# Later issue of the pair-sum matmuls on the tensor queue, with the step schedule around the batch-group boundary and the final tail moved to suit

A Trainium2 kernel in raw Bass, reviewed for correctness before it was run.

## The reference

~~~python
import numpy as np
import jax
import jax.numpy as jnp
def _softmax(x, axis=-1):
    return jax.nn.softmax(x, axis=axis)
def _gelu(x):
    return jax.nn.gelu(x, approximate=True)
def _silu(x):
    return jax.nn.silu(x)
def _sigmoid(x):
    return jax.nn.sigmoid(x)
def _layernorm(x, axis=-1, eps=1e-05):
    m = jnp.mean(x, axis=axis, keepdims=True)
    v = jnp.var(x, axis=axis, keepdims=True)
    return (x - m) / jnp.sqrt(v + eps)
def _scatter_add(tgt, idx, src, axis=0):
    return tgt.at[idx].add(src)
def _segment_sum(src, seg, n):
    return jax.ops.segment_sum(src, seg, n)
kernel_name = 'mk_dlrm_tower_d1_rec_r8_250044'
def setup_inputs(seed: int=0):
    np.random.seed(seed)
    _w = jnp.asarray
    def _rec_inputs():
        import jax
        import jax.numpy as jnp
        _tk = jax.random.key(seed)
        dense_ctx = jax.random.normal(jax.random.fold_in(_tk, 190), (2048, 16), jnp.float32)
        ids = jnp.stack([jax.random.randint(jax.random.fold_in(_tk, 200 + f), (2048,), 0, v, jnp.int32) for f, v in enumerate([1250, 1250, 12500, 12500, 1000, 1250, 1000, 125000, 125000, 1250, 12500, 1000, 125000, 1250, 125000, 12500, 125000, 1000, 1250, 12500, 1000, 1250, 1250, 1000, 1250, 1250, 12500, 1000, 125000, 12500, 12500, 1000, 1250, 1000, 1250, 1000, 12500, 1000, 1250, 12500])], axis=1)
        tbl_0 = 0.05 * jax.random.normal(jax.random.fold_in(_tk, 500 + 0), (1250, 32), jnp.float32)
        tbl_1 = 0.05 * jax.random.normal(jax.random.fold_in(_tk, 500 + 1), (1250, 32), jnp.float32)
        tbl_2 = 0.05 * jax.random.normal(jax.random.fold_in(_tk, 500 + 2), (12500, 32), jnp.float32)
        tbl_3 = 0.05 * jax.random.normal(jax.random.fold_in(_tk, 500 + 3), (12500, 32), jnp.float32)
        tbl_4 = 0.05 * jax.random.normal(jax.random.fold_in(_tk, 500 + 4), (1000, 32), jnp.float32)
        tbl_5 = 0.05 * jax.random.normal(jax.random.fold_in(_tk, 500 + 5), (1250, 32), jnp.float32)
        tbl_6 = 0.05 * jax.random.normal(jax.random.fold_in(_tk, 500 + 6), (1000, 32), jnp.float32)
        tbl_7 = 0.05 * jax.random.normal(jax.random.fold_in(_tk, 500 + 7), (125000, 32), jnp.float32)
        tbl_8 = 0.05 * jax.random.normal(jax.random.fold_in(_tk, 500 + 8), (125000, 32), jnp.float32)
        tbl_9 = 0.05 * jax.random.normal(jax.random.fold_in(_tk, 500 + 9), (1250, 32), jnp.float32)
        tbl_10 = 0.05 * jax.random.normal(jax.random.fold_in(_tk, 500 + 10), (12500, 32), jnp.float32)
        tbl_11 = 0.05 * jax.random.normal(jax.random.fold_in(_tk, 500 + 11), (1000, 32), jnp.float32)
        tbl_12 = 0.05 * jax.random.normal(jax.random.fold_in(_tk, 500 + 12), (125000, 32), jnp.float32)
        tbl_13 = 0.05 * jax.random.normal(jax.random.fold_in(_tk, 500 + 13), (1250, 32), jnp.float32)
        tbl_14 = 0.05 * jax.random.normal(jax.random.fold_in(_tk, 500 + 14), (125000, 32), jnp.float32)
        tbl_15 = 0.05 * jax.random.normal(jax.random.fold_in(_tk, 500 + 15), (12500, 32), jnp.float32)
        tbl_16 = 0.05 * jax.random.normal(jax.random.fold_in(_tk, 500 + 16), (125000, 32), jnp.float32)
        tbl_17 = 0.05 * jax.random.normal(jax.random.fold_in(_tk, 500 + 17), (1000, 32), jnp.float32)
        tbl_18 = 0.05 * jax.random.normal(jax.random.fold_in(_tk, 500 + 18), (1250, 32), jnp.float32)
        tbl_19 = 0.05 * jax.random.normal(jax.random.fold_in(_tk, 500 + 19), (12500, 32), jnp.float32)
        tbl_20 = 0.05 * jax.random.normal(jax.random.fold_in(_tk, 500 + 20), (1000, 32), jnp.float32)
        tbl_21 = 0.05 * jax.random.normal(jax.random.fold_in(_tk, 500 + 21), (1250, 32), jnp.float32)
        tbl_22 = 0.05 * jax.random.normal(jax.random.fold_in(_tk, 500 + 22), (1250, 32), jnp.float32)
        tbl_23 = 0.05 * jax.random.normal(jax.random.fold_in(_tk, 500 + 23), (1000, 32), jnp.float32)
        tbl_24 = 0.05 * jax.random.normal(jax.random.fold_in(_tk, 500 + 24), (1250, 32), jnp.float32)
        tbl_25 = 0.05 * jax.random.normal(jax.random.fold_in(_tk, 500 + 25), (1250, 32), jnp.float32)
        tbl_26 = 0.05 * jax.random.normal(jax.random.fold_in(_tk, 500 + 26), (12500, 32), jnp.float32)
        tbl_27 = 0.05 * jax.random.normal(jax.random.fold_in(_tk, 500 + 27), (1000, 32), jnp.float32)
        tbl_28 = 0.05 * jax.random.normal(jax.random.fold_in(_tk, 500 + 28), (125000, 32), jnp.float32)
        tbl_29 = 0.05 * jax.random.normal(jax.random.fold_in(_tk, 500 + 29), (12500, 32), jnp.float32)
        tbl_30 = 0.05 * jax.random.normal(jax.random.fold_in(_tk, 500 + 30), (12500, 32), jnp.float32)
        tbl_31 = 0.05 * jax.random.normal(jax.random.fold_in(_tk, 500 + 31), (1000, 32), jnp.float32)
        tbl_32 = 0.05 * jax.random.normal(jax.random.fold_in(_tk, 500 + 32), (1250, 32), jnp.float32)
        tbl_33 = 0.05 * jax.random.normal(jax.random.fold_in(_tk, 500 + 33), (1000, 32), jnp.float32)
        tbl_34 = 0.05 * jax.random.normal(jax.random.fold_in(_tk, 500 + 34), (1250, 32), jnp.float32)
        tbl_35 = 0.05 * jax.random.normal(jax.random.fold_in(_tk, 500 + 35), (1000, 32), jnp.float32)
        tbl_36 = 0.05 * jax.random.normal(jax.random.fold_in(_tk, 500 + 36), (12500, 32), jnp.float32)
        tbl_37 = 0.05 * jax.random.normal(jax.random.fold_in(_tk, 500 + 37), (1000, 32), jnp.float32)
        tbl_38 = 0.05 * jax.random.normal(jax.random.fold_in(_tk, 500 + 38), (1250, 32), jnp.float32)
        tbl_39 = 0.05 * jax.random.normal(jax.random.fold_in(_tk, 500 + 39), (12500, 32), jnp.float32)
        _rk = jax.random.fold_in(_tk, 7)
        W_top1 = 0.0354441 * jax.random.normal(jax.random.fold_in(_tk, 801), (796, 512), jnp.float32)
        W_top2 = 0.0441942 * jax.random.normal(jax.random.fold_in(_tk, 802), (512, 256), jnp.float32)
        W_top3 = 0.0625 * jax.random.normal(jax.random.fold_in(_tk, 803), (256, 1), jnp.float32)
        b_top1 = jnp.zeros((512,), jnp.float32)
        b_top2 = jnp.zeros((256,), jnp.float32)
        return (dense_ctx, ids, tbl_0, tbl_1, tbl_2, tbl_3, tbl_4, tbl_5, tbl_6, tbl_7, tbl_8, tbl_9, tbl_10, tbl_11, tbl_12, tbl_13, tbl_14, tbl_15, tbl_16, tbl_17, tbl_18, tbl_19, tbl_20, tbl_21, tbl_22, tbl_23, tbl_24, tbl_25, tbl_26, tbl_27, tbl_28, tbl_29, tbl_30, tbl_31, tbl_32, tbl_33, tbl_34, tbl_35, tbl_36, tbl_37, tbl_38, tbl_39, W_top1, b_top1, W_top2, b_top2, W_top3)
    dense_ctx, ids, tbl_0, tbl_1, tbl_2, tbl_3, tbl_4, tbl_5, tbl_6, tbl_7, tbl_8, tbl_9, tbl_10, tbl_11, tbl_12, tbl_13, tbl_14, tbl_15, tbl_16, tbl_17, tbl_18, tbl_19, tbl_20, tbl_21, tbl_22, tbl_23, tbl_24, tbl_25, tbl_26, tbl_27, tbl_28, tbl_29, tbl_30, tbl_31, tbl_32, tbl_33, tbl_34, tbl_35, tbl_36, tbl_37, tbl_38, tbl_39, W_top1, b_top1, W_top2, b_top2, W_top3 = _rec_inputs()
    def _L0_rec_setup():
        import jax, jax.numpy as jnp
        import numpy as np
        NUM_FIELDS = 40
        _I_IDX, _J_IDX = np.triu_indices(NUM_FIELDS, k=1)
        key = jax.random.key(seed)
        k1, k2 = jax.random.split(key)
        batch, num_fields, embed_dim = (1024, NUM_FIELDS, 32)
        num_interactions = num_fields * (num_fields - 1) // 2
        embeddings = jax.random.normal(k1, (batch, num_fields, embed_dim), dtype=jnp.float32)
        W = jax.random.normal(k2, (num_interactions, embed_dim, embed_dim), dtype=jnp.float32)
        return {'embeddings': embeddings, 'W': W}
    _L0_rec_all = _L0_rec_setup()
    _L0_rec_in = {k: v for k, v in _L0_rec_all.items() if k in ('W',)}
    del _L0_rec_all
    return {'dense_ctx': dense_ctx, 'ids': ids, 'tbl_0': tbl_0, 'tbl_1': tbl_1, 'tbl_2': tbl_2, 'tbl_3': tbl_3, 'tbl_4': tbl_4, 'tbl_5': tbl_5, 'tbl_6': tbl_6, 'tbl_7': tbl_7, 'tbl_8': tbl_8, 'tbl_9': tbl_9, 'tbl_10': tbl_10, 'tbl_11': tbl_11, 'tbl_12': tbl_12, 'tbl_13': tbl_13, 'tbl_14': tbl_14, 'tbl_15': tbl_15, 'tbl_16': tbl_16, 'tbl_17': tbl_17, 'tbl_18': tbl_18, 'tbl_19': tbl_19, 'tbl_20': tbl_20, 'tbl_21': tbl_21, 'tbl_22': tbl_22, 'tbl_23': tbl_23, 'tbl_24': tbl_24, 'tbl_25': tbl_25, 'tbl_26': tbl_26, 'tbl_27': tbl_27, 'tbl_28': tbl_28, 'tbl_29': tbl_29, 'tbl_30': tbl_30, 'tbl_31': tbl_31, 'tbl_32': tbl_32, 'tbl_33': tbl_33, 'tbl_34': tbl_34, 'tbl_35': tbl_35, 'tbl_36': tbl_36, 'tbl_37': tbl_37, 'tbl_38': tbl_38, 'tbl_39': tbl_39, 'W_top1': W_top1, 'b_top1': b_top1, 'W_top2': W_top2, 'b_top2': b_top2, 'W_top3': W_top3, 'L0_rec_W': _L0_rec_in['W']}
def reference(dense_ctx, ids, tbl_0, tbl_1, tbl_2, tbl_3, tbl_4, tbl_5, tbl_6, tbl_7, tbl_8, tbl_9, tbl_10, tbl_11, tbl_12, tbl_13, tbl_14, tbl_15, tbl_16, tbl_17, tbl_18, tbl_19, tbl_20, tbl_21, tbl_22, tbl_23, tbl_24, tbl_25, tbl_26, tbl_27, tbl_28, tbl_29, tbl_30, tbl_31, tbl_32, tbl_33, tbl_34, tbl_35, tbl_36, tbl_37, tbl_38, tbl_39, W_top1, b_top1, W_top2, b_top2, W_top3, L0_rec_W):
    import jax
    import jax.numpy as jnp
    def _L0_rec_ref(embeddings, W):
        import jax, jax.numpy as jnp
        import numpy as np
        NUM_FIELDS = 40
        _I_IDX, _J_IDX = np.triu_indices(NUM_FIELDS, k=1)
        vi = embeddings[:, _I_IDX, :]
        vj = embeddings[:, _J_IDX, :]
        return jnp.einsum('bke,kef,bkf->bk', vi, W, vj)
    e = jnp.stack([tbl_0[ids[:, 0]], tbl_1[ids[:, 1]], tbl_2[ids[:, 2]], tbl_3[ids[:, 3]], tbl_4[ids[:, 4]], tbl_5[ids[:, 5]], tbl_6[ids[:, 6]], tbl_7[ids[:, 7]], tbl_8[ids[:, 8]], tbl_9[ids[:, 9]], tbl_10[ids[:, 10]], tbl_11[ids[:, 11]], tbl_12[ids[:, 12]], tbl_13[ids[:, 13]], tbl_14[ids[:, 14]], tbl_15[ids[:, 15]], tbl_16[ids[:, 16]], tbl_17[ids[:, 17]], tbl_18[ids[:, 18]], tbl_19[ids[:, 19]], tbl_20[ids[:, 20]], tbl_21[ids[:, 21]], tbl_22[ids[:, 22]], tbl_23[ids[:, 23]], tbl_24[ids[:, 24]], tbl_25[ids[:, 25]], tbl_26[ids[:, 26]], tbl_27[ids[:, 27]], tbl_28[ids[:, 28]], tbl_29[ids[:, 29]], tbl_30[ids[:, 30]], tbl_31[ids[:, 31]], tbl_32[ids[:, 32]], tbl_33[ids[:, 33]], tbl_34[ids[:, 34]], tbl_35[ids[:, 35]], tbl_36[ids[:, 36]], tbl_37[ids[:, 37]], tbl_38[ids[:, 38]], tbl_39[ids[:, 39]]], axis=1)
    z = _L0_rec_ref(e, L0_rec_W)
    z = z.reshape(z.shape[0], -1)
    h = jnp.concatenate([z, dense_ctx], axis=1)
    h = jnp.maximum(h @ W_top1 + b_top1, 0.0)
    h = jnp.maximum(h @ W_top2 + b_top2, 0.0)
    y = h @ W_top3
    return y
_drawn_inputs = setup_inputs
def setup_inputs(seed=0):
    import zlib
    import numpy as np
    out = dict(_drawn_inputs(seed))
    spreads = {'b_top1': (0.0, 0.1), 'b_top2': (0.0, 0.1)}
    factors = {}
    for name, (base, spread) in spreads.items():
        noise = np.random.default_rng([zlib.crc32(name.encode()), seed]).standard_normal(out[name].shape)
        drawn = base * np.exp(spread * noise) if base else spread * noise
        out[name] = jnp.asarray(drawn.astype(out[name].dtype))
    for name, factor in factors.items():
        out[name] = (out[name] * factor).astype(out[name].dtype)
    return out
~~~

## The kernel before

This version passed the check below.

~~~python
from contextlib import ExitStack
import concourse.bass as bass
from concourse import mybir
F32 = mybir.dt.float32
F32R = mybir.dt.float32r
I32 = mybir.dt.int32
U32 = mybir.dt.uint32
ALU = mybir.AluOpType
ACT = mybir.ActivationFunctionType
P = 128
BATCH, FIELDS, E, DENSE = 2048, 40, 32, 16
H1, H2 = 512, 256
B = 512
GROUPS = BATCH // B
ROW_TILES = B // P
FPC = P // E
CHUNKS = FIELDS // FPC
def first_field(c, c_i):
    return 1 if c_i == c else 0
UNITS = [(c, jj, c_i) for c in range(CHUNKS) for c_i in range(c + 1) for jj in range(first_field(c, c_i), FPC)]
N_UNITS = len(UNITS)
PAIRS = []
for _c in range(CHUNKS):
    for _ci in range(_c + 1):
        _n = UNITS.index((_c, first_field(_c, _ci), _ci))
        _left = FPC - first_field(_c, _ci)
        while _left:
            PAIRS.append((_n, min(2, _left)))
            _n, _left = _n + PAIRS[-1][1], _left - PAIRS[-1][1]
N_PAIRS = len(PAIRS)
SLOTS = 3
Z_UNITS = P // FPC
TILE_PAIRS = [[]]
for _p, (_n, _count) in enumerate(PAIRS):
    if sum(PAIRS[q][1] for q in TILE_PAIRS[-1]) + _count > Z_UNITS:
        TILE_PAIRS.append([])
    TILE_PAIRS[-1].append(_p)
Z_TILES = len(TILE_PAIRS)
Z_LAST = Z_TILES - 1
TILE_STARTS = [tile[0] for tile in TILE_PAIRS]
TILE_ENDS = [tile[-1] for tile in TILE_PAIRS]
def z_place(n):
    t = sum(PAIRS[p][0] <= n for p in TILE_STARTS) - 1
    quads = 3 if t == Z_LAST else 4
    pos, quad = divmod(n - PAIRS[TILE_STARTS[t]][0], quads)
    assert pos < E // FPC
    return t, quad, pos
GATHER_SLOTS = 5
TURNS = CHUNKS // GATHER_SLOTS
SLOT_GATHERS = 16 * ROW_TILES * FPC
TURN_IDS = GATHER_SLOTS * FPC * ROW_TILES
EARLY = 5
EARLY_PAIRS = EARLY * (EARLY + 1)
FILLS = FPC + 1
def pair_slot(p):
    return p % N_PAIRS % SLOTS
def pair_before(p):
    return next(q for q in range(p - 1, p - N_PAIRS, -1) if pair_slot(q) == pair_slot(p))
W_COLS = N_UNITS * P
W_PIECES = 10
PIECE = W_COLS // W_PIECES
STAGES = 3
TURN_SPREAD = 12
SPLIT_LEAD = 3
N_M1, N_M2 = H1 // P, H2 // P
def group_steps(last):
    end = N_PAIRS + (0 if last else EARLY_PAIRS)
    after = {p: [] for p in range(end)}
    def spread(steps, first, end):
        for k, step in enumerate(steps):
            after[first + k * (end - first) // len(steps)].append(step)
    def split_and_turn(c, split_at, first, end):
        after[split_at].append(("split", c))
        spread([("turn", c, f) for f in range(FILLS)], first, end)
    for c in range(EARLY + 1, CHUNKS):
        first, end_turn = c * (c - 1), c * (c + 1)
        begin = max(first, end_turn - TURN_SPREAD)
        split_and_turn(c, max(first, begin - SPLIT_LEAD), begin, end_turn)
    steps = []
    if last:
        spread([("layer1", 0, t) for t in range(Z_LAST)], N_PAIRS - 14, N_PAIRS)
        for p in range(EARLY_PAIRS, N_PAIRS):
            steps += [("multiply", p)] + ([("add", p - 2)]) + after[p]
        return (steps + [("layer1", 1, 0), ("layer1", 1, 1), ("add", N_PAIRS - 2), ("layer1", 1, 2), ("add", N_PAIRS - 1)]
                + [("layer1", 1, t) for t in range(3, Z_LAST)] + [("layer1", 2, t) for t in range(Z_LAST)]
                + [("layer1", m, Z_LAST) for m in range(3)] + [("layer1", 3, t) for t in range(Z_TILES)]
                + [("layer2", m, k) for k in range(N_M1) for m in range(N_M2)] + [("layer3",)])
    q = N_PAIRS
    split_and_turn(CHUNKS, q - 18, q - 16, q - 9)
    spread([("layer1", 0, t) for t in range(Z_LAST)], q - 7, q)
    after[q + 1].append(("layer1", 0, Z_LAST))
    split_and_turn(CHUNKS + 1, q, q + 1, q + 2)
    split_and_turn(CHUNKS + 2, q + 2, q + 2, q + 5)
    spread([("layer1", 1, t) for t in range(Z_TILES)], q + 5, q + 9)
    split_and_turn(CHUNKS + 3, q + 7, q + 9, q + 11)
    spread([("layer1", 2, t) for t in range(Z_TILES)], q + 11, q + 15)
    spread([("layer1", 3, t) for t in range(Z_TILES)], q + 15, q + 18)
    split_and_turn(CHUNKS + 4, q + 16, q + 18, q + 20)
    spread([("layer2", m, k) for m in range(N_M2) for k in range(N_M1)], q + 20, q + 25)
    split_and_turn(CHUNKS + 5, q + 23, q + 25, q + 30)
    for p in range(EARLY_PAIRS, end):
        steps += [("multiply", p), ("add", p - 2)] + after[p]
    return steps + [("layer3",)]
def bank_uses(steps):
    return [s for s in steps if s[0] in ("turn", "layer3") or s[0] == "layer1" and s[2] == Z_LAST
            or s[0] == "layer2" and s[2] == N_M1 - 1]
LOOP_STEPS = group_steps(False)
LAST_STEPS = group_steps(True)
LOOP_USES = bank_uses(LOOP_STEPS)
USES = len(LOOP_USES)
LAST_USES = [s for s in bank_uses(LAST_STEPS) if s[0] in ("turn", "layer3") or s[:2] == ("layer1", 0)]
FIRST_STEPS = [("split", CHUNKS)] + [("turn", CHUNKS, f) for f in range(FILLS)] + [
    step for step in LOOP_STEPS if step[0] in ("split", "turn") and step[1] > CHUNKS
    or step[0] in ("multiply", "add") and step[1] >= N_PAIRS]
FIRST_USES = [LOOP_USES.index(step) for step in bank_uses(FIRST_STEPS)]
def use_count(steps, step):
    if steps is not FIRST_STEPS:
        return 1
    use = LOOP_USES.index(step)
    return min([k for k in FIRST_USES if k > use] + [USES]) - use
assert all(LOOP_STEPS.index(("add", N_PAIRS + p)) > LOOP_STEPS.index(("layer1", N_M1 - 1, t))
           for t, p in enumerate(TILE_ENDS) if p < EARLY_PAIRS - 2)
assert all(LOOP_STEPS.index(("layer1", 0, t)) > LOOP_STEPS.index(("add", p))
           for t, p in enumerate(TILE_ENDS) if p >= EARLY_PAIRS - 2)
assert EARLY + 1 <= CHUNKS - N_M1
assert LAST_USES[:FILLS * (CHUNKS - EARLY - 1)] == LOOP_USES[:FILLS * (CHUNKS - EARLY - 1)]
def dlrm_kernel(nc, tables, ids, dense_t, w_int, w1, b1, w2, b2, w3, out):
    with ExitStack() as ctx:
        def sb(name, shape, dt=F32):
            return ctx.enter_context(nc.sbuf_tensor(name, shape, dt))
        def psum(name, shape):
            return ctx.enter_context(nc.psum_tensor(name, shape, F32))
        def sem(name):
            return ctx.enter_context(nc.semaphore(name))
        w_parts = sb("w_parts", [P, W_COLS], F32R)
        ej_parts = sb("ej_parts", [P, 2, FPC, B], F32R)
        e_t = sb("e_t", [P, CHUNKS, B])
        prod = sb("prod", [P, SLOTS, 2, B])
        z_t = sb("z_t", [P, Z_TILES, B])
        w1_sb = sb("w1_sb", [P, Z_TILES, H1])
        w2_sb = sb("w2_sb", [P, H1 // P, H2])
        w3_sb = sb("w3_sb", [P, H2 // P])
        b1_sb = sb("b1_sb", [P, H1 // P])
        b2_sb = sb("b2_sb", [P, H2 // P])
        rows = sb("rows", [P, GATHER_SLOTS, ROW_TILES * FPC, E])
        parts = sb("parts", [P, ROW_TILES * FPC, 2, 2, E], F32R)
        ids_all = sb("ids_all", [P, GROUPS * ROW_TILES * FIELDS], I32)
        ids_now = sb("ids_now", [P, ROW_TILES * FIELDS], I32)
        eye = sb("eye", [P, P])
        eye_r = sb("eye_r", [P, P], F32R)
        ones = sb("ones", [P, 2 * E - FPC])
        y_sb = sb("y_sb", [P, GROUPS * ROW_TILES])
        prod_flat = prod[:].rearrange("p s u b -> p (s u b)")
        h1_sb = e_t[:, CHUNKS - N_M1:CHUNKS, :]
        h2_sb = z_t[:, Z_LAST - N_M2:Z_LAST, :]
        y_rows = prod_flat[0:GROUPS * ROW_TILES, 0:P]
        stages = [prod_flat[:, 0:PIECE], z_t[:].rearrange("p t b -> p (t b)")[:, 0:PIECE],
                  e_t[:].rearrange("p c b -> p (c b)")[:, 0:PIECE]]
        u_ps = psum("u_ps", [P, 2 * SLOTS, B])
        z_ps = psum("z_ps", [P, B])
        shared_ps = psum("shared_ps", [P, B])
        s_ids = sem("s_ids")
        s_ids_now = sem("s_ids_now")
        s_blank = sem("s_blank")
        s_const = sem("s_const")
        s_ones_blank = sem("s_ones_blank")
        s_ones = sem("s_ones")
        s_eye_r = sem("s_eye_r")
        s_stage = [sem(f"s_stage{i}") for i in range(STAGES)]
        s_w_high = sem("s_w_high")
        s_w_split = sem("s_w_split")
        s_mlp_w = sem("s_mlp_w")
        s_z_blank = sem("s_z_blank")
        s_dense = sem("s_dense")
        s_rows = [sem(f"s_rows{i}") for i in range(GATHER_SLOTS)]
        s_slot_open = sem("s_slot_open")
        s_high = sem("s_high")
        s_low = sem("s_low")
        s_filled = sem("s_filled")
        s_drained = sem("s_drained")
        s_u = sem("s_u")
        s_prod = sem("s_prod")
        s_added = sem("s_added")
        s_z_out = sem("s_z_out")
        s_tail = sem("s_tail")
        s_tail_relu = sem("s_tail_relu")
        s_y_turned = sem("s_y_turned")
        s_y_rows = sem("s_y_rows")
        s_out = sem("s_out")
        def past(g, p):
            return g * N_PAIRS + (SLOTS + p + 1)
        def used(g, step, last=False):
            return g * USES + (2 * USES + (LAST_USES if last else LOOP_USES).index(step) + 1)
        def turned(g, c, f):
            if c <= EARLY:
                return g * USES + (USES + LOOP_USES.index(("turn", CHUNKS + c, f)) + 1)
            return used(g, ("turn", c, f))
        def layer1_ps(m, last):
            return u_ps[:, [None, 4, 5, 0][m], :] if last and m else shared_ps[:]
        def layer2_ps(m, last):
            return u_ps[:, 2 + m, :] if last else shared_ps[:]
        assert [pair_slot(N_PAIRS - k) for k in (3, 2, 1)] == [2, 0, 1]
        block = ctx.enter_context(nc.Block())
        @block.sync
        def _(sp):
            sp.dma_start(ids_all[:], ids).then_inc(s_ids, 16)
            for q in range(W_PIECES):
                if q >= STAGES:
                    sp.wait_ge(s_w_split, q - STAGES + 1)
                for r in range(P // E):
                    sp.dma_start(stages[q % STAGES][E * r:E * r + E, :],
                                 w_int[:, PIECE * q:PIECE * (q + 1)]).then_inc(s_stage[q % STAGES], 16)
            sp.dma_start(w1_sb[:], w1).then_inc(s_mlp_w, 16)
            sp.dma_start(w2_sb[:], w2).then_inc(s_mlp_w, 16)
            sp.dma_start(w3_sb[:], w3).then_inc(s_mlp_w, 16)
            sp.dma_start(b1_sb[:], b1).then_inc(s_mlp_w, 16)
            sp.dma_start(b2_sb[:], b2).then_inc(s_mlp_w, 16)
            sp.wait_ge(s_z_blank, 1)
            dense_rows = z_t[3 * E:3 * E + DENSE, Z_LAST, :]
            sp.dma_start(dense_rows, dense_t[:, 0:B]).then_inc(s_dense, 16)
            with sp.Fori(1, GROUPS) as g:
                sp.wait_ge(s_filled, g * USES + (USES + LOOP_USES.index(("layer1", N_M1 - 1, Z_LAST)) + 1))
                sp.dma_start(dense_rows, dense_t[:, bass.ds(g * B, B)]).then_inc(s_dense, 16)
            sp.wait_ge(s_y_rows, 1)
            sp.dma_start(out, y_rows).then_inc(s_out, 16)
            sp.wait_ge(s_out, 16)
        @block.gpsimd
        def _(pool):
            pool.memset(eye[:], 0.0).then_inc(s_blank, 1)
            pool.wait_ge(s_blank, 1)
            pool.affine_select(out=eye[:], in_=eye[:], compare_op=ALU.not_equal, fill=1.0, base=0,
                               pattern=[[-1, P]], channel_multiplier=1).then_inc(s_const, 1)
            pool.wait_ge(s_ids, 16)
            with pool.Fori(0, GROUPS) as g:
                for c in range(CHUNKS):
                    turn, slot = divmod(c, GATHER_SLOTS)
                    if slot == 0:
                        pool.tensor_copy(ids_now[:, turn * TURN_IDS:(turn + 1) * TURN_IDS],
                                         ids_all[:, bass.ds(g * (ROW_TILES * FIELDS) + turn * TURN_IDS, TURN_IDS)]
                                         ).then_inc(s_ids_now, 1)
                        pool.wait_ge(s_ids_now, g * TURNS + (turn + 1))
                    if c >= GATHER_SLOTS:
                        pool.wait_ge(s_filled, turned(g, c - GATHER_SLOTS, FILLS - 1))
                    else:
                        place = turned(-1, c + GATHER_SLOTS, FILLS - 1)
                        pool.wait_ge(s_filled, g * USES + place)
                    pool.sem_inc(s_slot_open, 1)
                    for f in range(FPC):
                        for t in range(ROW_TILES):
                            at = (FPC * c + f) * ROW_TILES + t
                            pool.indirect_dma_start(
                                out=rows[:, slot, t * FPC + f, :], out_offset=None, in_=tables[FPC * c + f],
                                in_offset=bass.IndirectOffsetOnAxis(ap=ids_now[:, at:at + 1].bitcast(U32), axis=0),
                            ).then_inc(s_rows[slot], 16)
        @block.scalar
        def _(act):
            act.sem_inc(s_drained, USES + FIRST_USES[0])
            act.sem_inc(s_z_out, 1)
            act.wait_ge(s_const, 1)
            act.copy(eye_r[:], eye[:]).then_inc(s_eye_r, 1)
            for q in range(W_PIECES):
                act.wait_ge(s_stage[q % STAGES], 16 * (P // E) * (q // STAGES + 1))
                act.copy(w_parts[:, PIECE * q:PIECE * (q + 1)], stages[q % STAGES]).then_inc(s_w_high, 1)
            act.wait_ge(s_mlp_w, 5 * 16)
            def split(g, c):
                turn, slot = divmod(c, GATHER_SLOTS)
                act.wait_ge(s_rows[slot], g * (SLOT_GATHERS * TURNS) + SLOT_GATHERS * (turn + 1))
                twice = rows[:, slot].unsqueeze(2).to_broadcast([P, ROW_TILES * FPC, 2, E])
                act.copy(parts[:, :, :, 0, :], twice).then_inc(s_high, 1)
            def run(g, steps, last=False):
                for step in steps:
                    if step[0] == "split":
                        split(g + step[1] // CHUNKS, step[1] % CHUNKS)
                    if step[0] == "turn":
                        _, c, f = step
                        act.wait_ge(s_filled, used(g, step, last))
                        dst = ej_parts[:, c % 2, f, :] if f < FPC else e_t[:, c % CHUNKS, :]
                        act.copy(dst, shared_ps[:]).then_inc(s_drained, use_count(steps, step))
                    if step[0] == "add" and step[1] % N_PAIRS in TILE_ENDS:
                        t = TILE_ENDS.index(step[1] % N_PAIRS)
                        top = 3 * E if t == Z_LAST else P
                        act.wait_ge(s_added, past(g, step[1]))
                        act.copy(z_t[0:top, t, :], z_ps[0:top, :]).then_inc(s_z_out, 1)
                    if step[0] == "layer1" and step[2] == Z_LAST:
                        m = step[1]
                        own_bank = last and m > 0
                        if own_bank:
                            act.wait_ge(s_tail, m)
                        else:
                            act.wait_ge(s_filled, used(g, step, last))
                        act.activation(h1_sb[:, m, :], layer1_ps(m, last), ACT.Relu,
                                       bias=b1_sb[:, m:m + 1]).then_inc(s_tail_relu if own_bank else s_drained, 1)
                    if step[0] == "layer2" and step[2] == N_M1 - 1:
                        m = step[1]
                        if last:
                            act.wait_ge(s_tail, N_M1 - 1 + m + 1)
                        else:
                            act.wait_ge(s_filled, used(g, step))
                        act.activation(h2_sb[:, m, :], layer2_ps(m, last), ACT.Relu,
                                       bias=b2_sb[:, m:m + 1]).then_inc(s_tail_relu if last else s_drained, 1)
                    if step[0] == "layer3":
                        act.wait_ge(s_filled, used(g, step, last))
                        act.copy(y_sb[:, bass.ds(g * ROW_TILES, ROW_TILES)], shared_ps[:, 0:ROW_TILES]
                                 ).then_inc(s_drained, 1)
            run(-1, FIRST_STEPS)
            with act.Fori(0, GROUPS - 1) as g:
                run(g, LOOP_STEPS)
            run(GROUPS - 1, LAST_STEPS, last=True)
            act.wait_ge(s_y_turned, 1)
            act.copy(y_rows, shared_ps[0:GROUPS * ROW_TILES, 0:P]).then_inc(s_y_rows, 1)
        @block.vector
        def _(dve):
            dve.sem_inc(s_prod, SLOTS)
            dve.memset(ones[:], 0.0).then_inc(s_ones_blank, 1)
            dve.wait_ge(s_ones_blank, 1)
            for m in range(FPC):
                dve.memset(ones[E * m:E * m + E, E - FPC + m:E - FPC + m + 1], 1.0).then_inc(s_ones, 1)
            dve.memset(z_t[3 * E:P, Z_LAST, :], 0.0).then_inc(s_z_blank, 1)
            half = slice(P // 2, P)
            for q in range(W_PIECES):
                dve.wait_ge(s_w_high, q + 1)
                w_q = w_parts[half, PIECE * q:PIECE * (q + 1)]
                dve.tensor_tensor(w_q, stages[q % STAGES][half, :], w_q.bitcast(F32), ALU.subtract
                                  ).then_inc(s_w_split, 1)
            def split(g, c):
                dve.wait_ge(s_high, g * CHUNKS + (c + 1))
                twice = rows[:, c % GATHER_SLOTS].unsqueeze(2).to_broadcast([P, ROW_TILES * FPC, 2, E])
                dve.tensor_tensor(parts[:, :, :, 1, :], twice, parts[:, :, :, 0, :].bitcast(F32),
                                  ALU.subtract).then_inc(s_low, 1)
            def run(g, steps):
                for step in steps:
                    if step[0] == "split":
                        split(g + step[1] // CHUNKS, step[1] % CHUNKS)
                    if step[0] == "multiply":
                        p = step[1]
                        first, count = PAIRS[p % N_PAIRS]
                        c, jj, c_i = UNITS[first]
                        in_psum = 2 * pair_slot(p)
                        dve.wait_ge(s_u, g * N_PAIRS + (p + 1))
                        dve.wait_ge(s_added, past(g, pair_before(p)))
                        if c_i == c:
                            dve.wait_ge(s_drained, turned(g + p // N_PAIRS, c, FPC))
                        e_i = e_t[:, c_i:c_i + 1, :].to_broadcast([P, count, B])
                        dve.tensor_tensor(prod[:, pair_slot(p), 0:count, :], u_ps[:, in_psum:in_psum + count, :], e_i,
                                          ALU.mult).then_inc(s_prod, 1)
            run(-1, FIRST_STEPS)
            with dve.Fori(0, GROUPS - 1) as g:
                run(g, LOOP_STEPS)
            run(GROUPS - 1, LAST_STEPS)
        @block.tensor
        def _(pe):
            pe.sem_inc(s_added, SLOTS)
            pe.sem_inc(s_filled, USES + FIRST_USES[0])
            four_parts = parts[:].rearrange("p n a b e -> p n (a b e)")
            whole_rows = rows[:].rearrange("p s (t f) e -> p s t (f e)", f=FPC)
            pe.wait_ge(s_eye_r, 1)
            pe.wait_ge(s_ones, FPC)
            pe.wait_ge(s_w_split, W_PIECES)
            pe.wait_ge(s_mlp_w, 5 * 16)
            def run(g, steps, last=False):
                def shared_free(step):
                    pe.wait_ge(s_drained, used(g, step, last) - 1 if isinstance(g, int) else
                               g * USES + (2 * USES + (LAST_USES if last else LOOP_USES).index(step)))
                for step in steps:
                    if step[0] == "turn":
                        _, c, f = step
                        if f == 0:
                            pe.wait_ge(s_low, (g + c // CHUNKS) * CHUNKS + (c % CHUNKS + 1))
                        shared_free(step)
                        for t in range(ROW_TILES):
                            cols = shared_ps[:, t * P:(t + 1) * P]
                            if f < FPC:
                                mm = pe.matmul(cols, four_parts[:, t * FPC + f, :], eye_r[:], start=True, stop=True)
                            else:
                                mm = pe.transpose(cols, whole_rows[:, c % CHUNKS % GATHER_SLOTS, t, :], eye[:])
                        mm.then_inc(s_filled, use_count(steps, step))
                    if step[0] == "multiply":
                        p = step[1]
                        first, count = PAIRS[p % N_PAIRS]
                        in_psum = 2 * pair_slot(p)
                        pe.wait_ge(s_prod, past(g, pair_before(p)))
                        for u in range(count):
                            c, jj, c_i = UNITS[first + u]
                            if c_i == 0:
                                pe.wait_ge(s_drained, turned(g + p // N_PAIRS, c, jj))
                            w = w_parts[:, P * (first + u):P * (first + u + 1)]
                            mm = pe.matmul(u_ps[:, in_psum + u, :], w, ej_parts[:, c % 2, jj, :],
                                           start=True, stop=True)
                        mm.then_inc(s_u, 1)
                    if step[0] == "add":
                        p = step[1]
                        first, count = PAIRS[p % N_PAIRS]
                        pe.wait_ge(s_prod, past(g, p))
                        for u in range(count):
                            n = first + u
                            t, quad, pos = z_place(n)
                            if u == 0 and p % N_PAIRS in TILE_STARTS:
                                pe.wait_ge(s_z_out, (g + p // N_PAIRS) * Z_TILES + (t + 1))
                            last_of_quad = not any(z_place(k)[:2] == (t, quad) for k in range(n + 1, N_UNITS))
                            mm = pe.matmul(z_ps[E * quad:E * quad + E, :],
                                           ones[:, E - FPC - FPC * pos:2 * E - FPC - FPC * pos],
                                           prod[:, pair_slot(p), u, :], start=(pos == 0), stop=last_of_quad)
                        mm.then_inc(s_added, 1)
                    if step[0] == "layer1":
                        _, m, t = step
                        own_bank = last and m > 0
                        if t == 0 and own_bank:
                            pe.wait_ge(s_prod, past(g, N_PAIRS - (2 if m == 3 else 3)))
                        elif t == 0:
                            shared_free((step[0], m, Z_LAST))
                        if m == 0:
                            pe.wait_ge(s_z_out, g * Z_TILES + (t + 2))
                        if m == 0 and t == Z_LAST:
                            pe.wait_ge(s_dense, g * 16 + 16)
                        mm = pe.matmul(layer1_ps(m, last), w1_sb[:, t, m * P:(m + 1) * P],
                                       z_t[:, t, :], start=(t == 0), stop=(t == Z_LAST))
                        if t == Z_LAST:
                            mm.then_inc(s_tail if own_bank else s_filled, 1)
                    if step[0] == "layer2":
                        _, m, k = step
                        if not last and k == 0:
                            shared_free((step[0], m, N_M1 - 1))
                        if last and m == 0:
                            if k == 0:
                                pe.wait_ge(s_drained, used(g, ("layer1", 0, Z_LAST), last))
                                pe.wait_ge(s_prod, past(g, N_PAIRS - 1))
                            else:
                                pe.wait_ge(s_tail_relu, k)
                        mm = pe.matmul(layer2_ps(m, last), w2_sb[:, k, m * P:(m + 1) * P],
                                       h1_sb[:, k, :], start=(k == 0), stop=(k == N_M1 - 1))
                        if k == N_M1 - 1:
                            mm.then_inc(s_tail if last else s_filled, 1)
                    if step[0] == "layer3":
                        if last:
                            pe.wait_ge(s_tail_relu, N_M1 - 1 + N_M2)
                        shared_free(step)
                        for t in range(ROW_TILES):
                            for k in range(N_M2):
                                mm = pe.matmul(shared_ps[:, t:t + 1], h2_sb[:, k, t * P:(t + 1) * P],
                                               w3_sb[:, k:k + 1], start=(k == 0), stop=(k == N_M2 - 1))
                        mm.then_inc(s_filled, 1)
            run(-1, FIRST_STEPS)
            with pe.Fori(0, GROUPS - 1) as g:
                run(g, LOOP_STEPS)
            run(GROUPS - 1, LAST_STEPS, last=True)
            pe.wait_ge(s_drained, used(GROUPS - 1, ("layer3",), last=True))
            pe.matmul(shared_ps[0:GROUPS * ROW_TILES, 0:P], y_sb[:], eye[:], start=True, stop=True
                      ).then_inc(s_y_turned, 1)
def pair_index(i, j):
    return i * FIELDS - i * (i + 1) // 2 + j - i - 1
def unit_pairs():
    none = FIELDS * (FIELDS - 1) // 2
    return [[pair_index(FPC * c_i + s, FPC * c + jj) if FPC * c_i + s < FPC * c + jj else none
             for s in range(FPC)] for c, jj, c_i in UNITS]
def z_row_sources():
    pairs = FIELDS * (FIELDS - 1) // 2
    none = pairs + DENSE
    source = [[none] * Z_TILES for _ in range(P)]
    for n, four in enumerate(unit_pairs()):
        t, quad, pos = z_place(n)
        for s, k in enumerate(four):
            source[E * quad + FPC * pos + s][t] = k if k < pairs else none
    for d in range(DENSE):
        source[3 * E + d][Z_LAST] = pairs + d
    return source
def kernel(**inputs):
    import numpy as np
    import concourse.bacc as bacc
    from concourse.bass_utils import run_bass_kernel_spmd
    x = {k: np.asarray(v) for k, v in inputs.items()}
    w = np.concatenate([x["L0_rec_W"], np.zeros((1, E, E), np.float32)])
    w = w[np.array(unit_pairs()).reshape(-1)].transpose(2, 0, 1).reshape(E, W_COLS)
    w1 = np.concatenate([x["W_top1"], np.zeros((1, H1), np.float32)])[np.array(z_row_sources())]
    arrays = {
        "ids": x["ids"].reshape(GROUPS, ROW_TILES, P, FIELDS).transpose(2, 0, 3, 1).reshape(P, -1),
        "dense_t": x["dense_ctx"].T,
        "w_int": w,
        "w1": w1,
        "b1": x["b_top1"].reshape(H1 // P, P).T,
        "w2": x["W_top2"].reshape(H1 // P, P, H2).transpose(1, 0, 2),
        "b2": x["b_top2"].reshape(H2 // P, P).T,
        "w3": x["W_top3"].reshape(H2 // P, P).T,
    }
    for f in range(FIELDS):
        arrays[f"tbl_{f}"] = x[f"tbl_{f}"]
    arrays = {k: np.ascontiguousarray(v) for k, v in arrays.items()}
    nc = bacc.Bacc("TRN2", target_bir_lowering=False, num_devices=1)
    ap = {k: nc.dram_tensor(k, a.shape, mybir.dt.from_np(a.dtype), kind="ExternalInput").ap()
          for k, a in arrays.items()}
    y = nc.dram_tensor("y", (GROUPS * ROW_TILES, P), F32, kind="ExternalOutput").ap()
    dlrm_kernel(nc, [ap[f"tbl_{f}"] for f in range(FIELDS)], ap["ids"], ap["dense_t"], ap["w_int"],
                ap["w1"], ap["b1"], ap["w2"], ap["b2"], ap["w3"], y)
    r = run_bass_kernel_spmd(nc, [arrays], core_ids=[0])
    return r.results[0]["y"].reshape(BATCH, 1)
~~~

## The change

Each pair of units is multiplied on the tensor engine, scaled by the vector engine, and then summed into the z bank by an "add" matmul. The change issues that add `SLOTS` (three) pairs behind its multiply instead of two, so the tensor engine gives the vector product one more pair of time before waiting on it. The last layer-1 step of block 0 and the turns of the next group's first chunks move later to follow the delayed final add. The tail gains the third outstanding add, and the two schedule assertions use the new lag.

~~~diff
--- before.py
+++ after.py
@@ -79,28 +79,28 @@
     steps = []
     if last:
         spread([("layer1", 0, t) for t in range(Z_LAST)], N_PAIRS - 14, N_PAIRS)
         for p in range(EARLY_PAIRS, N_PAIRS):
-            steps += [("multiply", p)] + ([("add", p - 2)]) + after[p]
-        return (steps + [("layer1", 1, 0), ("layer1", 1, 1), ("add", N_PAIRS - 2), ("layer1", 1, 2), ("add", N_PAIRS - 1)]
+            steps += [("multiply", p), ("add", p - SLOTS)] + after[p]
+        return (steps + [("add", N_PAIRS - 3), ("layer1", 1, 0), ("layer1", 1, 1), ("add", N_PAIRS - 2), ("layer1", 1, 2), ("add", N_PAIRS - 1)]
                 + [("layer1", 1, t) for t in range(3, Z_LAST)] + [("layer1", 2, t) for t in range(Z_LAST)]
                 + [("layer1", m, Z_LAST) for m in range(3)] + [("layer1", 3, t) for t in range(Z_TILES)]
                 + [("layer2", m, k) for k in range(N_M1) for m in range(N_M2)] + [("layer3",)])
     q = N_PAIRS
     split_and_turn(CHUNKS, q - 18, q - 16, q - 9)
     spread([("layer1", 0, t) for t in range(Z_LAST)], q - 7, q)
-    after[q + 1].append(("layer1", 0, Z_LAST))
-    split_and_turn(CHUNKS + 1, q, q + 1, q + 2)
-    split_and_turn(CHUNKS + 2, q + 2, q + 2, q + 5)
+    after[q + 2].append(("layer1", 0, Z_LAST))
+    split_and_turn(CHUNKS + 1, q, q + 2, q + 3)
+    split_and_turn(CHUNKS + 2, q + 2, q + 3, q + 5)
     spread([("layer1", 1, t) for t in range(Z_TILES)], q + 5, q + 9)
     split_and_turn(CHUNKS + 3, q + 7, q + 9, q + 11)
     spread([("layer1", 2, t) for t in range(Z_TILES)], q + 11, q + 15)
     spread([("layer1", 3, t) for t in range(Z_TILES)], q + 15, q + 18)
     split_and_turn(CHUNKS + 4, q + 16, q + 18, q + 20)
     spread([("layer2", m, k) for m in range(N_M2) for k in range(N_M1)], q + 20, q + 25)
     split_and_turn(CHUNKS + 5, q + 23, q + 25, q + 30)
     for p in range(EARLY_PAIRS, end):
-        steps += [("multiply", p), ("add", p - 2)] + after[p]
+        steps += [("multiply", p), ("add", p - SLOTS)] + after[p]
     return steps + [("layer3",)]
 def bank_uses(steps):
     return [s for s in steps if s[0] in ("turn", "layer3") or s[0] == "layer1" and s[2] == Z_LAST
             or s[0] == "layer2" and s[2] == N_M1 - 1]
@@ -118,11 +118,11 @@
         return 1
     use = LOOP_USES.index(step)
     return min([k for k in FIRST_USES if k > use] + [USES]) - use
 assert all(LOOP_STEPS.index(("add", N_PAIRS + p)) > LOOP_STEPS.index(("layer1", N_M1 - 1, t))
-           for t, p in enumerate(TILE_ENDS) if p < EARLY_PAIRS - 2)
+           for t, p in enumerate(TILE_ENDS) if p < EARLY_PAIRS - SLOTS)
 assert all(LOOP_STEPS.index(("layer1", 0, t)) > LOOP_STEPS.index(("add", p))
-           for t, p in enumerate(TILE_ENDS) if p >= EARLY_PAIRS - 2)
+           for t, p in enumerate(TILE_ENDS) if p >= EARLY_PAIRS - SLOTS)
 assert EARLY + 1 <= CHUNKS - N_M1
 assert LAST_USES[:FILLS * (CHUNKS - EARLY - 1)] == LOOP_USES[:FILLS * (CHUNKS - EARLY - 1)]
 def dlrm_kernel(nc, tables, ids, dense_t, w_int, w1, b1, w2, b2, w3, out):
     with ExitStack() as ctx:
~~~

## The check

The check is the build for the chip, then a run in the instruction-level simulator with its race detector on. The run must end, and the outputs must be finite and agree with the reference within bounds. The ways it can end:

A. it passes
B. a data race: two accesses to the same memory (SBUF, PSUM or DRAM) that nothing orders, a PSUM bank conflict among them
C. a semaphore race: a wait that different increments can meet, or an increment or clear that is not ordered with a wait and can change what the wait sees
D. deadlock or hang: instructions wait on each other for ever, whether the build finds the cycle, the simulator stops, or the run times out
E. NaN or inf turns up in an output or on the way
F. wrong values: finite, but they differ from the reference by more than the check allows
G. a read of memory that was never written or still holds another tile's data, or an access out of bounds
H. the build refuses the kernel: no space, an operand or instruction that the hardware rules do not allow, or a check of the builder such as low-precision accumulation
I. the chip stops the program with an error

## The review, before the run

**Constants.** `CHUNKS` = 10, each (c, c_i) yields two pairs, so `N_PAIRS` = 110. Chunk c owns pairs c(c+1) to (c+1)(c+2)−1. `EARLY_PAIRS` = 30, and q = 110 in the schedule.

**Product slots with lag 3.** Normally `pair_before(p)` is p−3. The vector multiply of p then waits for add p−3, which the tensor queue issues directly after its own multiply p. At the wrap, 110 % 3 ≠ 0, so `pair_before(110)` = 108, `pair_before(111)` = 109 and `pair_before(112)` = 107. Vector multiply 110 therefore waits for add 108, issued after tensor multiply 111. Tensor multiply 111 waits for product 109, which needs add 106. No cycle arises here.

**z bank and assertions.** Tiles end at pairs 16, 33, 49, 65, 81, 97 and 109. The only end below 27 is 16. Add 126 is issued at step 129, after `("layer1", 3, 0)` at step 125. Add 109 now comes at step 112, so `("layer1", 0, Z_LAST)` in `after[q + 2]` follows it. Both assertions hold.

**Adds across the loop.** `FIRST_STEPS` issues adds 110 to 136, and the next trip starts with add 27. The `s_added` counts stay contiguous.

**Tail.** Adds 107, 108 and 109 are all present. `layer1 1` into bank 4 still waits for product 107 through `past(g, N_PAIRS - 3)`.

**Shared bank and turns of chunk 11 (least trust).** Layer 1 of block 0 accumulates in `shared_ps` until step 112, so the turns of chunk 11 were also moved there: `split_and_turn(CHUNKS + 1, q, q + 2, q + 3)`. With five fills over one pair, `spread` puts all five in `after[112]`.

The list is built as `[("multiply", p), ("add", p - SLOTS)] + after[p]`. The turns therefore come after multiply 112.

Pair 112 is pair 2 of the next group. Chunk 0 owns only pairs 0 and 1, so pair 2 is chunk 1, c_i = 0, jj = 0 and 1. For these units the tensor engine executes `if c_i == 0: pe.wait_ge(s_drained, turned(g + p // N_PAIRS, c, jj))`. Since `c <= EARLY`, `turned` resolves to the use `("turn", 11, 0)` of the same step list. Multiply 112 thus waits for a turn that the same in-order queue issues later. In the old schedule the turns sat in `after[111]`, ahead of multiply 112.

**Can an early increment satisfy the wait?** `USES` = 50 turns + 4 + 2 + 1 = 57. `LOOP_USES` holds chunks 6 to 10 at indices 0 to 24, `("layer1", 0, Z_LAST)` at 25 and `("turn", 11, 0)` at 26.

In `run(-1, FIRST_STEPS)`, `s_drained` starts at `USES + FIRST_USES[0]` = 57 + 20 = 77. The first four turns of chunk 10 add one each. The fifth adds `use_count` = 26 − 24 = 2, giving 83. The wait for turn (11, 0) needs 57 + 26 + 1 = 84.

The 84th count comes from the scalar copy of turn (11, 0), which waits on `s_filled`. That is raised by the tensor turn standing behind the blocked multiply.

The vector engine finishes multiplies 110 and 111 and split 11, then waits on `s_u` for pair 112. The gather queue soon waits on `s_filled` as well. Nothing can move. This happens in the prologue, before the first loop trip, and the same order recurs in `LOOP_STEPS`.

**Chunk 12.** Its turns are at 113 and 114, and its first multiply is 116, so that order is safe. Later chunks are unmoved.

**Other failure kinds.** Everything before the stop (weight split, gathers, chunk 10 turns, `parts` reuse) is ordered as in the earlier version, so no race, unwritten read or numeric change comes first. Shapes, operands and allocations are unchanged, so the build has nothing new to refuse.

Chances: A 2%, B 1%, C 1%, D 94%, E 0%, F 1%, G 0%, H 1%, I 0%.

Forecast: D

## The result

The version deadlocked.

~~~text
DeadlockException: Deadlock detected!
simulate(): machine quiescent with 19 timeline(s) still parked — deadlock:
  core 0 I-1211: parked on SemWait { wait: SyncWait { sync_type: semaphore, id: 125, ant_name: Some("s_u"), wait_mode: sem_ge_imm, wait_value: Some(3), wait_reg: None }, receive_overhead_ns: 11 }
  core 0 I-2261: parked on DeviceAcquire { device: Engine { engine: PE, component: WAIT_STAGE }, role: OTHER, parts: DeviceParts { mask: 65535, mode: 0 } }
  core 0 I-2261: parked on SemWait { wait: SyncWait { sync_type: semaphore, id: 124, ant_name: Some("s_drained"), wait_mode: sem_ge_imm, wait_value: Some(84), wait_reg: None }, receive_overhead_ns: 29 }
  core 0 I-2263: parked on DeviceAcquire { device: Engine { engine: PE, component: WAIT_STAGE }, role: OTHER, parts: DeviceParts { mask: 65535, mode: 0 } }
  core 0 I-2265: parked on DeviceAcquire { device: Engine { engine: PE, component: WAIT_STAGE }, role: OTHER, parts: DeviceParts { mask: 65535, mode: 0 } }
  core 0 I-4703: parked on SemWait { wait: SyncWait { sync_type: semaphore, id: 123, ant_name: Some("s_filled"), wait_mode: sem_ge_reg, wait_value: None, wait_reg: Some("SP_tmp_114") }, receive_overhead_ns: 0 }
  core 0 I-479: parked on SemWait { wait: SyncWait { sync_type: semaphore, id: 123, ant_name: Some("s_filled"), wait_mode: sem_ge_reg, wait_value: None, wait_reg: Some("Pool_tmp_476") }, receive_overhead_ns: 8 }
  core 0 I-728: parked on SemWait { wait: SyncWait { sync_type: semaphore, id: 123, ant_name: Some("s_filled"), wait_mode: sem_ge_imm, wait_value: Some(84), wait_reg: None }, receive_overhead_ns: 8 }
  core 0 I-730: parked on DeviceAcquire { device: Engine { engine: Activation, component: WAIT_STAGE }, role: OTHER, parts: DeviceParts { mask: 65535, mode: 0 } }
  core 0 I-732: parked on DeviceAcquire { device: Engine { engine: Activation, component: WAIT_STAGE }, role: OTHER, parts: DeviceParts { mask: 65535, mode: 0 } }
  core 0 I-734: parked on DeviceAcquire { device: Engine { engine: Activation, component: WAIT_STAGE }, role: OTHER, parts: DeviceParts { mask: 65535, mode: 0 } }
  core 0 I-736: parked on DeviceAcquire { device: Engine { engine: Activation, component: WAIT_STAGE }, role: OTHER, parts: DeviceParts { mask: 65535, mode: 0 } }
  core 0 I-738: parked on DeviceAcquire { device: Engine { engine: Activation, component: WAIT_STAGE }, role: OTHER, parts: DeviceParts { mask: 65535, mode: 0 } }
  core 0 I-740: parked on DeviceAcquire { device: Engine { engine: Activation, component: WAIT_STAGE }, role: OTHER, parts: DeviceParts { mask: 65535, mode: 0 } }
[cut]
~~~

## The repair

A later version passed the same check. Against the failing version:

~~~diff
--- before.py
+++ after.py
@@ -88,9 +88,9 @@
     q = N_PAIRS
     split_and_turn(CHUNKS, q - 18, q - 16, q - 9)
     spread([("layer1", 0, t) for t in range(Z_LAST)], q - 7, q)
-    after[q + 2].append(("layer1", 0, Z_LAST))
-    split_and_turn(CHUNKS + 1, q, q + 2, q + 3)
-    split_and_turn(CHUNKS + 2, q + 2, q + 3, q + 5)
+    after[q + 1].append(("layer1", 0, Z_LAST))
+    split_and_turn(CHUNKS + 1, q, q + 1, q + 2)
+    split_and_turn(CHUNKS + 2, q + 2, q + 2, q + 5)
     spread([("layer1", 1, t) for t in range(Z_TILES)], q + 5, q + 9)
     split_and_turn(CHUNKS + 3, q + 7, q + 9, q + 11)
     spread([("layer1", 2, t) for t in range(Z_TILES)], q + 11, q + 15)
@@ -99,7 +99,8 @@
     spread([("layer2", m, k) for m in range(N_M2) for k in range(N_M1)], q + 20, q + 25)
     split_and_turn(CHUNKS + 5, q + 23, q + 25, q + 30)
     for p in range(EARLY_PAIRS, end):
-        steps += [("multiply", p), ("add", p - SLOTS)] + after[p]
+        adds = {q + 1: [q - 2, q - 1], q + 2: []}.get(p, [p - SLOTS])
+        steps += [("multiply", p)] + [("add", before) for before in adds] + after[p]
     return steps + [("layer3",)]
 def bank_uses(steps):
     return [s for s in steps if s[0] in ("turn", "layer3") or s[0] == "layer1" and s[2] == Z_LAST
~~~

## Which parts matter

Each of these was run through the same check:

- only the part of the repair at lines 91 to 93 (from `after[q + 2].append(("layer1", 0, Z_LAST))`) of the failing version: was refused by the build ("AssertionError:  /   line 123, in <module>: assert all(LOOP_STEPS.index(("layer1", 0, t)) > LOOP_STEPS.index(("add", p))")
- only the part of the repair at lines 102 to 102 (from `steps += [("multiply", p), ("add", p - SLOTS)] + after[p]`) of the failing version: deadlocked, as before

## Why

**The fault.** Two lines put the turns of chunk 11 behind their first user on the tensor queue:

- `split_and_turn(CHUNKS + 1, q, q + 2, q + 3)` gives `spread` five fills over one pair, so all five land in `after[112]`.
- `steps += [("multiply", p), ("add", p - SLOTS)] + after[p]` puts `after[112]` behind `("multiply", 112)`.

Pair 112 is pair 2 of the next group: chunk 1, `c_i` = 0, `jj` 0 and 1. It reads the `ej_parts` that those turns fill.

**Code order on the tensor queue.** In `FIRST_STEPS` the waiter, multiply 112, comes first. The turn `("turn", 11, 0)`, on which the awaited count depends, comes after it.

1. `s_drained` starts at `USES + FIRST_USES[0]` = 57 + 20 = 77. The turns of chunk 10 add 1+1+1+1+2, giving 83.
2. Multiply 112 waits on `turned(0, 1, 0)` = 57 + 26 + 1 = 84. This is the tool's `s_drained` wait, `wait_value: Some(84)`.
3. The 84th count is the scalar engine's copy of turn (11, 0). That copy waits for `s_filled` at `used(-1, ...)` = −57 + 114 + 26 + 1 = 84, which is I-728.
4. `s_filled` also stands at 83. Its next increment comes from the tensor engine's turn (11, 0), behind multiply 112.

The vector engine's `s_u` wait for 3 is its own multiply 112: −110 + 113 = 3. It follows from the same stop. The gather and sync queues' `s_filled` waits are downstream too. The stops of the tensor, scalar and vector engines lie in `run(-1, FIRST_STEPS)`, before their first loop trip.

**The repair.** `split_and_turn(CHUNKS + 1, q, q + 1, q + 2)` returns the five turns to `after[111]`, ahead of multiply 112. That removes the cycle.

It cannot stand alone. Block 0 of layer 1 accumulates in `shared_ps`, so its last step must come before those turns. That is why `after[q + 1].append(("layer1", 0, Z_LAST))` also returns.

That step in turn needs add 109, which lag 3 places at step 112. The new `adds` line issues 108 and 109 together at step 111 and none at 112. Every other add keeps the lag of three.

**What the part runs decide.** The `adds` line alone deadlocked as before, so the late add was not the cycle. Lines 91 to 93 alone were refused by the schedule assertion, since `("layer1", 0, Z_LAST)` then preceded add 109.

That assertion guards a real order. Without it, layer 1 would wait on `s_z_out` for a copy that follows add 109, which stands behind it on the same queue (not run). So lines 91 to 93 do not suffice without 102, and 102 does not suffice without them.

The repair is a cure: the checks stay as they were and the order itself changes.

**Not settled.** The three lines 91 to 93 were run only as one part. By the code, the `CHUNKS + 2` line is not needed against this deadlock: chunk 12's turns end at step 114 either way, and multiply 116 is their first user (not run). The tail's changes and the altered assertion bounds were left in place by the repair, and the repaired version passed with them.

## On a chip

The fault should hang a chip as well: the count that multiply 112 needs depends on a matmul behind it in the same queue. This rests on the code and on the Trainium skill's "TensorE: Matmul & The Clock Gate", which says that only weight loads are pulled ahead while matmuls stay in program order. No chip run is shown.

## The review in hindsight

The forecast D was right, and the tool's values match the review's: the `s_drained` wait for 84 on the tensor queue, and `s_u` as what holds the vector engine.

The deciding step was to expand `spread` for `split_and_turn(CHUNKS + 1, q, q + 2, q + 3)`, see that all five turns fall in `after[112]`, and then ask what pair 112 reads. Mapping it to chunk 1 with `c_i == 0` exposed the wait `turned(g + p // N_PAIRS, c, jj)`.

Counting `s_drained` from 77 to 83 then closed the possibility that the extra credit from `use_count` met the wait early. The review also found that the lag of three forms no cycle at the slot wrap. The passing repair bears this out in part: it still issues add 108 after multiply 111, but it moves add 109 ahead of multiply 112.

It did not say that moving the turns back would force the last layer-1 step of block 0 ahead of add 109 under the lag of three. That concerns the repair and not the forecast.

## What to carry to other kernels

When steps are delayed in a static schedule, list for each moved step its first consumer on the same in-order queue, and check that the producer still stands ahead of it. Expand helper functions such as `spread` with real numbers, because a one-pair interval puts every step at one place.

A schedule assertion covers only the pairs of steps it names. Here the assertions held in the deadlocking version, since none compared a turn with the first multiply that reads it. When one step is moved back, follow the chain on: here the turns, the layer-1 step and the final add had to move together.
